# A change to a kernel

A Trainium2 kernel in Tile for eight cores. Each change is traced through the code before it is run; then its result is given, and at the end why.

## The reference

~~~python
import numpy as np
import jax
import jax.numpy as jnp
def _softmax(x, axis=-1):
    return jax.nn.softmax(x, axis=axis)
def _gelu(x):
    return jax.nn.gelu(x, approximate=True)
def _silu(x):
    return jax.nn.silu(x)
def _sigmoid(x):
    return jax.nn.sigmoid(x)
def _layernorm(x, axis=-1, eps=1e-05):
    m = jnp.mean(x, axis=axis, keepdims=True)
    v = jnp.var(x, axis=axis, keepdims=True)
    return (x - m) / jnp.sqrt(v + eps)
def _scatter_add(tgt, idx, src, axis=0):
    return tgt.at[idx].add(src)
def _segment_sum(src, seg, n):
    return jax.ops.segment_sum(src, seg, n)
kernel_name = 'mk_adaln_ffn_d1_seqx_r8_eb8bde'
def setup_float32(seed: int=0):
    np.random.seed(seed)
    _w = jnp.asarray
    def _rec_inputs():
        import jax
        import jax.numpy as jnp
        _rk = jax.random.key(0)
        x = -1.394e-06 + 0.9999 * jax.random.normal(jax.random.fold_in(_rk, 1), (128, 32, 256), jnp.float32)
        _lenS = 32 - jax.random.randint(jax.random.fold_in(_rk, 7), (128,), 0, max(1, 32 // 4) + 1, jnp.int32)
        _lenS2 = 32 - jax.random.randint(jax.random.fold_in(_rk, 8), (128,), 0, max(1, 32 // 4) + 1, jnp.int32)
        cond_2048 = -0.00499425 + 1.0058 * jax.random.normal(jax.random.fold_in(_rk, 11), (128, 256), jnp.float32)
        return (x, cond_2048)
    x, cond_2048 = _rec_inputs()
    def _L0_cond_setup():
        import jax, jax.numpy as jnp
        import numpy as np
        B, T, D = (16, 128, 256)
        key = jax.random.key(0)
        k0, k1, k2, k3 = jax.random.split(key, 4)
        scale = 1.0 / np.sqrt(D)
        return {'initial_state': jax.random.normal(k0, (B, D), jnp.float32), 'inputs': jax.random.normal(k1, (B, T, D), jnp.float32), 'W_ih': jax.random.normal(k2, (D, 3 * D), jnp.float32) * scale, 'W_hh': jax.random.normal(k3, (D, 3 * D), jnp.float32) * scale, 'b_ih': jnp.zeros((3 * D,), jnp.float32), 'b_hh': jnp.zeros((3 * D,), jnp.float32)}
    _L0_cond_all = _L0_cond_setup()
    _L0_cond_in = {k: v for k, v in _L0_cond_all.items() if k in ('W_ih', 'W_hh', 'b_ih', 'b_hh')}
    del _L0_cond_all
    def _L0_ffn_setup():
        import jax, jax.numpy as jnp
        import numpy as np
        GROUP_SIZE = 64
        def ternary_quant(w_fp32, g=GROUP_SIZE):
            w = w_fp32.astype(jnp.bfloat16)
            w_g = w.reshape(-1, g)
            scale = jnp.clip(jnp.mean(jnp.abs(w_g), axis=-1, keepdims=True), 1e-08, None)
            q = jnp.clip(jnp.round(w_g / scale), -1, 1)
            w_hat = (q * scale).reshape(w.shape)
            return w + jax.lax.stop_gradient(w_hat - w)
        def rms_norm(x):
            eps = jnp.finfo(x.dtype).eps.astype(jnp.float32)
            xf = x.astype(jnp.float32)
            inv = jax.lax.rsqrt(jnp.mean(xf * xf, axis=-1, keepdims=True) + eps)
            return (xf * inv).astype(x.dtype)
        key = jax.random.key(0)
        k1, k2, k3 = jax.random.split(key, 3)
        B, S, D = (2, 256, 256)
        H = 4 * D
        x = jax.random.normal(k1, (B, S, D), dtype=jnp.float32).astype(jnp.bfloat16)
        w_gate_up = jax.random.normal(k2, (2 * H, D), dtype=jnp.float32) * 0.02
        w_proj = jax.random.normal(k3, (D, H), dtype=jnp.float32) * 0.02
        return {'x': x, 'w_gate_up': w_gate_up, 'w_proj': w_proj}
    _L0_ffn_all = _L0_ffn_setup()
    _L0_ffn_in = {k: v for k, v in _L0_ffn_all.items() if k in ('w_gate_up', 'w_proj')}
    del _L0_ffn_all
    return {'x': x, 'cond_2048': cond_2048, 'L0_cond_W_ih': _L0_cond_in['W_ih'], 'L0_cond_W_hh': _L0_cond_in['W_hh'], 'L0_cond_b_ih': _L0_cond_in['b_ih'], 'L0_cond_b_hh': _L0_cond_in['b_hh'], 'L0_ffn_w_gate_up': _L0_ffn_in['w_gate_up'], 'L0_ffn_w_proj': _L0_ffn_in['w_proj']}
def reference_float32(x, cond_2048, L0_cond_W_ih, L0_cond_W_hh, L0_cond_b_ih, L0_cond_b_hh, L0_ffn_w_gate_up, L0_ffn_w_proj):
    import jax
    import jax.numpy as jnp
    def _L0_cond_ref(initial_state, inputs, W_ih, W_hh, b_ih, b_hh):
        import jax, jax.numpy as jnp
        import numpy as np
        B, T, D = (16, 128, 256)
        def cell(h, x):
            gi = x @ W_ih + b_ih
            gh = h @ W_hh + b_hh
            i_r, i_z, i_n = jnp.split(gi, 3, axis=-1)
            h_r, h_z, h_n = jnp.split(gh, 3, axis=-1)
            r = jax.nn.sigmoid(i_r + h_r)
            z = jax.nn.sigmoid(i_z + h_z)
            n = jnp.tanh(i_n + r * h_n)
            h_new = (1.0 - z) * n + z * h
            return (h_new, h_new)
        xs = jnp.swapaxes(inputs, 0, 1)
        _, hs = jax.lax.scan(cell, initial_state, xs)
        return jnp.swapaxes(hs, 0, 1)
    def _L0_ffn_ref(x, w_gate_up, w_proj):
        import jax, jax.numpy as jnp
        import numpy as np
        GROUP_SIZE = 64
        def ternary_quant(w_fp32, g=GROUP_SIZE):
            w = w_fp32.astype(jnp.bfloat16)
            w_g = w.reshape(-1, g)
            scale = jnp.clip(jnp.mean(jnp.abs(w_g), axis=-1, keepdims=True), 1e-08, None)
            q = jnp.clip(jnp.round(w_g / scale), -1, 1)
            w_hat = (q * scale).reshape(w.shape)
            return w + jax.lax.stop_gradient(w_hat - w)
        def rms_norm(x):
            eps = jnp.finfo(x.dtype).eps.astype(jnp.float32)
            xf = x.astype(jnp.float32)
            inv = jax.lax.rsqrt(jnp.mean(xf * xf, axis=-1, keepdims=True) + eps)
            return (xf * inv).astype(x.dtype)
        wq_gu = ternary_quant(w_gate_up)
        gu = jnp.einsum('bsd,hd->bsh', x, wq_gu)
        gate, up = jnp.split(gu, 2, axis=-1)
        h = jax.nn.silu(gate) * up
        hn = rms_norm(h)
        wq_p = ternary_quant(w_proj)
        return jnp.einsum('bsh,dh->bsd', hn, wq_p)
    x = x + _L0_ffn_ref(_L0_cond_ref(cond_2048, x, L0_cond_W_ih, L0_cond_W_hh, L0_cond_b_ih, L0_cond_b_hh), L0_ffn_w_gate_up, L0_ffn_w_proj)
    return x
_drawn_inputs = setup_float32
def setup_float32(seed=0):
    import zlib
    import numpy as np
    out = dict(_drawn_inputs(seed))
    spreads = {'L0_cond_b_ih': (0.0, 0.1), 'L0_cond_b_hh': (0.0, 0.1)}
    factors = {}
    for name, (base, spread) in spreads.items():
        noise = np.random.default_rng([zlib.crc32(name.encode()), seed]).standard_normal(out[name].shape)
        drawn = base * np.exp(spread * noise) if base else spread * noise
        out[name] = jnp.asarray(drawn.astype(out[name].dtype))
    for name, factor in factors.items():
        out[name] = (out[name] * factor).astype(out[name].dtype)
    return out
def setup_inputs():
    return {k: jnp.asarray(v).astype(jnp.bfloat16) for k, v in setup_float32(0).items()}
def reference(**inputs):
    out = reference_float32(**{k: v.astype(jnp.float32) for k, v in inputs.items()})
    return jax.tree.map(lambda v: v.astype(jnp.bfloat16), out)
~~~

## The kernel

This version passes the check below. Lines that stand in the diff are not repeated here, as marked.

~~~python
import concourse.bass as bass
import concourse.tile as tile
from concourse import mybir
F32 = mybir.dt.float32
BF = mybir.dt.bfloat16
ACTF = mybir.ActivationFunctionType
ALU = mybir.AluOpType
ET = mybir.EngineType
B, T, D, H = 16, 32, 256, 1024
EPS = 1.1920928955078125e-07
CORES = ("core_a", "core_b", "hbm")
def input_shard_spec():
    return {
        "x": (CORES, None, None),
        "cond_2048": (CORES, None),
        "L0_ffn_w_gate_up": (CORES, None),
        "L0_ffn_w_proj": (None, CORES),
    }
def kernel(tc, ins, outs):
    nc = tc.nc
    x, cond = ins["x"], ins["cond_2048"]
    w_ih, w_hh = ins["L0_cond_W_ih"], ins["L0_cond_W_hh"]
    b_ih, b_hh = ins["L0_cond_b_ih"], ins["L0_cond_b_hh"]
    w_gu, w_pj = ins["L0_ffn_w_gate_up"], ins["L0_ffn_w_proj"]
    out = outs[0]
    group = [list(range(8))]
    with (
        tc.sbuf_pool(name="const", bufs=1) as cp,
        tc.sbuf_pool(name="work", bufs=4) as wp,
        tc.psum_pool(name="ring", bufs=1) as rp,
        tc.psum_pool(name="psum", bufs=3) as pp,
    ):
        ident = cp.tile([128, 128], BF, name="ident")
        xt = [cp.tile([128, 256], BF, name=f"xt{c}") for c in range(4)]
        wih = cp.tile([128, 2, 768], BF, name="wih")
        whh_rz = cp.tile([128, 2, 512], BF, name="whh_rz")
        whh_n = cp.tile([128, 2, 256], BF, name="whh_n")
        whv = cp.tile([128, 2, 2, 256], BF, name="whv")
        ct = cp.tile([B, 256], BF, name="ct")
        bias = cp.tile([128, 128], BF, name="bias")
        wn = cp.tile([128, 12, 64], BF, name="wn")
        x2 = cp.tile([128, 2, T * B], BF, name="x2")
        x4 = cp.tile([128, 2, T * B], BF, name="x4")
        hT = cp.tile([128, 2, T * B], BF, name="hT")
        h0 = cp.tile([128, 2, B], BF, name="h0")
        H0 = cp.tile([128, 2, B], BF, name="H0")
        ws_gu = cp.tile([128, 512], BF, name="ws_gu")
        ws_pj = cp.tile([128, 256], BF, name="ws_pj")
        ev_gu = cp.tile([128, 8, 512], BF, name="ev_gu")
        ev_pj = cp.tile([128, 8, 256], BF, name="ev_pj")
        eye2 = cp.tile([128, 12], BF, name="eye2")
        selRZ = cp.tile([128, 2, 2, B], BF, name="selRZ")
        selN = cp.tile([128, 2, B, 2], BF, name="selN")
# ... lines 54 to 65 stand in the diff
        Zb = rp.tile([128, 16, 2, B], F32, name="Zb")
        spare = rp.tile([128, 512], F32, name="spare")
        Nb = [rp.tile([128, 8, 2, B, 2], F32, name=f"Nb{i}") for i in range(2)]
        nc.vector.memset(busy[:], 0.0)
        nc.vector.memset(bias[:], 0.0)
        def xsrc(t0, n):
            return x[:, t0 : t0 + n, :].rearrange("b t d -> t b d")
        def wsrc(w, lo, hi):
            return w[:, lo:hi].rearrange("(k p) n -> p k n", p=128)
        nc.sync.dma_start(out=wih[:], in_=wsrc(w_ih, 0, 768))
        nc.scalar.dma_start(out=ct[:], in_=cond[:, :])
        nc.gpsimd.dma_start(out=bias[6:12, :], in_=b_hh[:].rearrange("(m p) -> m p", p=128))
        nc.sync.dma_start(out=xt[0][:], in_=xsrc(0, 8))
        nc.scalar.dma_start(out=bias[0:6, :], in_=b_ih[:].rearrange("(m p) -> m p", p=128))
        nc.sync.dma_start(out=whh_rz[:], in_=wsrc(w_hh, 0, 512))
        nc.scalar.dma_start(out=whh_n[:], in_=wsrc(w_hh, 512, 768))
        nc.sync.dma_start(
            out=wn[:, 0:8, :].rearrange("p (a g) e -> p a (g e)", a=2),
            in_=w_gu[:, :].rearrange("(a p) d -> p a d", p=128),
        )
        nc.sync.dma_start(
            out=wn[:, 8:12, :].rearrange("p (a g) e -> p a (g e)", a=2),
            in_=w_pj[:, :].rearrange("(a p) h -> p a h", p=128),
        )
        for c in range(1, 4):
            nc.sync.dma_start(out=xt[c][:], in_=xsrc(8 * c, 8))
        for i, (t0, n) in enumerate(groups):
            if n == 8:
                xtail[i] = xt[t0 // 8]
            else:
                xtail[i] = cp.tile([n * B, 256], BF, name=f"xtail{i}")
                nc.sync.dma_start(out=xtail[i][:], in_=xsrc(t0, n))
        nc.vector.memset(warm[:], 0.0)
        nc.vector.memset(ident[:], 0.0)
        nc.vector.memset(eye2[:], 0.0)
        nc.scalar.activation(out=warm[:], in_=warm[:], func=ACTF.Silu)
        nc.gpsimd.affine_select(
            out=ident[:], in_=ident[:], compare_op=ALU.not_equal, fill=1.0,
            base=0, pattern=[[-1, 128]], channel_multiplier=1,
        )
        nc.gpsimd.affine_select(
# ... lines 107 to 113 stand in the diff
        def rows(lo, n):
            return eye2[:, lo : lo + n].unsqueeze(2).to_broadcast([128, n, B])
        nc.vector.tensor_tensor(out=selRZ[:].rearrange("p g m b -> p (g m) b"), in0=rows(0, 4), in1=rows(6, 4), op=ALU.add)
        nc.vector.tensor_copy(out=selN[:, :, :, 0], in_=rows(10, 2))
        nc.vector.scalar_tensor_tensor(out=selN[:, :, :, 1], in0=rows(4, 2), scalar=2.0, in1=rows(10, 2),
                                       op0=ALU.mult, op1=ALU.add)
        with (
            tc.collective(
                replica_groups=group,
                shared_outs=[ev_gu[:], ev_pj[:]] + [r[:] for r in recv],
                sems=2 + len(groups),
            ) as cc,
            tc.manual_schedule(engines={ET.PE, ET.Activation, ET.DVE, ET.Pool}),
        ):
            def mm(o, lhsT, rhs, start=False):
                nc.tensor.matmul(o, lhsT=lhsT, rhs=rhs, start=start, stop=False, skip_group_check=True)
            def keep_warm(cols):
                while cols > 0:
# ... lines 132 to 138 stand in the diff
                for k in range(2):
                    nc.tensor.transpose(p[:, k, :], xt[c][:, k * 128 : (k + 1) * 128], ident[:])
                return p
            def gi(g, t0, n, par=None, start=False):
                ts = slice(t0 * B, (t0 + n) * B)
                q = t0 % 16
                items = []
                for m in range(2):
                    for k in range(2):
                        def one(m=m, k=k):
                            w = wih[:, k, g * 256 + m * 128 : g * 256 + m * 128 + 128]
                            st = start and m == 0 and k == 0
                            if g == 2:
                                src = x4[:, k, ts].rearrange("p (t s b) -> p t s b", s=2, b=B)[:, :, par, :]
                                mm(Nb[par][:, q // 2 : (q + n) // 2, m, :, 1], w, src, start=st)
                            else:
                                src = x2[:, k, ts].rearrange("p (t b) -> p t b", b=B)
                                mm((Rb if g == 0 else Zb)[:, q : q + n, m, :], w, src, start=st)
                        items.append((max(32, n * B // (2 if g == 2 else 1)), one))
                return items
            def bias_mm(g, t0, n, par=None):
                q = t0 % 16
                if g == 2:
                    mm(Nb[par][:, q // 2 : (q + n) // 2].rearrange("p t m b s -> p t (m b s)"), bias[:],
                       selN[:].rearrange("p m b s -> p (m b s)").unsqueeze(1).to_broadcast([128, n // 2, 64]))
                else:
                    mm((Rb if g == 0 else Zb)[:, q : q + n].rearrange("p t m b -> p t (m b)"), bias[:],
                       selRZ[:, g].rearrange("p m b -> p (m b)").unsqueeze(1).to_broadcast([128, n, 32]))
            def refill(g, t0, n, par=None):
                q = t0 % 16
                if g == 2:
                    o = Nb[par][:, q // 2 : (q + n) // 2].rearrange("p t m b s -> p t (m b s)")
                    i = tN[:].rearrange("p m b s -> p (m b s)").unsqueeze(1).to_broadcast([128, n // 2, 64])
                else:
                    o = (Rb if g == 0 else Zb)[:, q : q + n].rearrange("p t m b -> p t (m b)")
                    i = tRZ[:, g].rearrange("p m b -> p (m b)").unsqueeze(1).to_broadcast([128, n, 32])
                nc.scalar.copy(o, i)
            def wb(g, half, m, k):
                ms = slice(m * 128, m * 128 + 128)
                if half:
                    return whv[:, k, 0 if g == 0 else 1, ms]
                if g == 2:
                    return whh_n[:, k, ms]
                return whh_rz[:, k, g * 256 + m * 128 : g * 256 + m * 128 + 128]
            def hr(t, half, v):
                for m in range(2):
                    for k in range(2):
                        mm(Rb[:, t % 16, m, :], wb(0, half, m, k), v[:, k, :])
            def hn(t, half, v):
                for m in range(2):
                    for k in range(2):
                        mm(Nb[t % 2][:, (t % 16) // 2, m, :, :], wb(2, half, m, k),
                           v[:, k, :].unsqueeze(2).to_broadcast([128, B, 2]))
            def hz(t, v):
                for m in range(2):
# ... lines 194 to 202 stand in the diff
                gr = [q for q, (g0, gn) in enumerate(groups) if g0 <= t0 < g0 + gn][0]
                off = (t0 - groups[gr][0]) * B
                st = {}
                def pe(a):
                    if a == 0:
                        st["g"] = pp.tile([128, 2, nj, nt], F32, name="g")
                    j = j0 + a
                    for s in range(2):
                        for k in range(2):
                            o = k * 256 + (j % 2) * 128
# ... lines 213 to 291 stand in the diff
                cc.remote_dma_broadcast_einops(recv[i][:], ot[:nt], remote_sem=cc.sems[2 + i],
# ... lines 293 to 310 stand in the diff
                        if q[0][0] > budget:
                            break
                        budget -= q[0][0]
                        q.pop(0)[1]()
                    else:
# ... lines 316 to 322 stand in the diff
            wq = cp.tile([128, 12, 64], BF, name="wq")
            qwork, qdone = [], []
# ... lines 325 to 338 stand in the diff
                    while qwork and qwork[0][0] == kind and cost + qcost[kind] <= budget:
                        i1 = qwork.pop(0)[1] + 1
                        cost += qcost[kind]
                    budget -= cost
                    q = slice(2 * i0, 2 * i1)
                    if kind == "red":
                        nc.vector.tensor_reduce(out=asum[:, q], in_=wn[:, q], axis=mybir.AxisListType.X, op=ALU.add,
                                                apply_absolute_value=True)
# ... lines 347 to 362 stand in the diff
                for k in range(2):
                    for a in range(2):
                        nc.tensor.transpose(p[:, k * 256 + a * 128 : k * 256 + a * 128 + 128],
                                            w[:, a * 256 + k * 128 : a * 256 + k * 128 + 128], ident[:])
                act_q.insert(0, (300, lambda: (nc.scalar.copy(ws_gu[:, 256:512], p[:, 256:512]),
                                               pool_q.append(lambda: wgather(0, ev_gu, ws_gu)))))
                act_q.insert(0, (300, lambda: nc.scalar.copy(ws_gu[:, 0:256], p[:, 0:256])))
            def quant_pj():
                p = pp.tile([128, 256], BF, name="g")
                w = wq[:].rearrange("p g e -> p (g e)")
                for a in range(2):
                    nc.tensor.transpose(p[:, a * 128 : a * 128 + 128], w[:, 512 + a * 128 : 640 + a * 128], ident[:])
                act_q.insert(0, (300, lambda: (nc.scalar.copy(ws_pj[:], p[:]),
                                               pool_q.append(lambda: wgather(1, ev_pj, ws_pj)))))
            def wgather(i, ev, ws):
                cc.remote_dma_broadcast_einops(ev[:], ws[:], remote_sem=cc.sems[i], repeat="R p f -> S p R f")
                cc.wait_inc(cc.sems[i], 16, acquire=[ev[:]])
            keep_warm(3584)
            pc = pp.tile([128, 2, B], BF, name="g")
            for k in range(2):
                nc.tensor.transpose(pc[:, k, :], ct[:, k * 128 : (k + 1) * 128], ident[:B, :B])
            nc.vector.tensor_scalar_mul(H0[:], pc[:], 2.0)
            nc.vector.tensor_copy(h0[:], pc[:])
            p0 = x_transpose(0)
            for lo, hi in ((0, 64), (64, 128)):
                nc.vector.tensor_scalar_mul(x2[:, :, lo:hi], p0[:, :, lo:hi], 2.0)
                nc.scalar.mul(out=x4[:, :, lo:hi], in_=p0[:, :, lo:hi], mul=4.0)
            def now(items):
                for _, f in items:
                    f()
            def quarter(c):
                t0 = 4 * c
                for g, par in ((0, None), (2, 0), (2, 1), (1, None)):
                    gi_q[par] += gi(g, t0, 4, par) + [(128, lambda g=g, par=par: bias_mm(g, t0, 4, par))]
            now(gi(0, 0, 4, start=True))
            now(gi(2, 0, 4, 0, start=True))
            now(gi(1, 0, 4, start=True))
            bias_mm(0, 0, 4)
            wt, queued = None, set()
            fill, refills, later = [], [], []
            h_prev = h0[:]
            u = v = None
            ob = None
            for t in range(T):
                Rt, Nt, Zt = Rb[:, t % 16], Nb[t % 2][:, (t % 16) // 2], Zb[:, t % 16]
                trt = tr[t % 2]
                if t == 0:
                    hr(0, False, H0)
                    bias_mm(2, 0, 4, 0)
                    hn(0, False, H0)
                    bias_mm(1, 0, 4)
                    hz(0, H0)
                else:
                    hr(t, False, u)
                    hn(t, False, u)
                    hz(t, Hs)
                nc.scalar.activation(out=trt[:, :, :, 1], in_=Rt, func=ACTF.Tanh, scale=0.25)
                if t == 1:
# ... lines 421 to 427 stand in the diff
                tz = wp.tile([128, 2, B], F32, name="tz")
                nc.scalar.activation(out=tz[:], in_=Zt, func=ACTF.Tanh, scale=0.25)
                if refills:
                    a = refills.pop(0)
                    refill(*a)
# ... lines 433 to 440 stand in the diff
                                               op1=ALU.mult, reverse0=True)
                Hs = hT[:, :, t * B : (t + 1) * B]
                nc.vector.scalar_tensor_tensor(out=Hs, in0=v[:], scalar=1.0 if t == 0 else 0.5, in1=u[:],
                                               op0=ALU.mult, op1=ALU.add)
                if t == 0:
                    now(gi(2, 0, 4, 1, start=True))
                    bias_mm(2, 0, 4, 1)
                    for f in (qsign, qabs):
                        act_q.extend([(305, lambda f=f, p=p: f(slice(4 * p, 4 * p + 4))) for p in range(3)])
                if t in (1, 4, 6):
                    quarter({1: 1, 4: 2, 6: 3}[t])
                if 3 <= t <= 5:
                    p = x_transpose(t - 2)
                    cs = slice((t - 2) * 128, (t - 1) * 128)
                    act_q.insert(0, (300, lambda cs=cs, p=p: nc.scalar.mul(out=x2[:, :, cs], in_=p[:], mul=2.0)))
                    act_q.insert(0, (300, lambda cs=cs, p=p: nc.scalar.mul(out=x4[:, :, cs], in_=p[:], mul=4.0)))
                if t == 7:
                    pt = pp.tile([128, 128], F32, name="g")
                    mm(pt[:, 0:64], bias[:], selN[:].rearrange("p m b s -> p (m b s)"), start=True)
                    mm(pt[:, 64:128], bias[:], selRZ[:].rearrange("p g m b -> p (g m b)"))
                    act_q.append((160, lambda: nc.scalar.copy(tN[:].rearrange("p m b s -> p (m b s)"), pt[:, 0:64])))
                    act_q.append((160, lambda: nc.scalar.copy(tRZ[:].rearrange("p g m b -> p (g m b)"), pt[:, 64:128])))
                if t >= 8 and t % 4 == 0 and t + 8 < T:
                    fill.extend([(0, t + 8, 4), (1, t + 8, 4), (2, t + 8, 4, 0), (2, t + 8, 4, 1)])
                for j, a in enumerate(fill):
                    if a[0] != 2 or a[3] == t % 2:
# ... lines 467 to 517 stand in the diff
~~~

## The check

Each version is built for the chip and then run in the instruction-level simulator with its race detector on. The run must end, and the outputs must be finite and agree with the reference within bounds. A version can fail by a data race, a semaphore race, a deadlock, NaN or inf, wrong values, a read of memory that it has not written, or a refusal by the build. The simulator fills memory that was never written with NaN and refuses most reads of bytes that still belong to an earlier tile. Tile gives a tile its slot at its first write; tiles of one tag take their slots in the order in which the code first writes them, while other ready work may be reordered; a deadlock over slots is found when the kernel is built.

## Change 1, to the kernel above

~~~diff
--- before.py
+++ after.py
@@ -54,12 +54,11 @@
         tRZ = cp.tile([128, 2, 2, B], F32, name="tRZ")
         tN = cp.tile([128, 2, B, 2], F32, name="tN")
         tr = [cp.tile([128, 2, B, 2], F32, name=f"tr{i}") for i in range(2)]
-        ones = cp.tile([128, 1], BF, name="ones")
         mhalf = cp.tile([128, 1], F32, name="mhalf")
         warm = cp.tile([128, 8], F32, name="warm")
         busy = cp.tile([128, 512], BF, name="busy")
-        pieces = [(4 * i, 4, 4) for i in range(7)] + [(28, 3, 4), (31, 1, 4)]
-        groups = [(0, 8), (8, 8), (16, 8), (24, 4), (28, 4)]
+        pieces = [(4 * i, 4, 4) for i in range(5)] + [(t0, 2, 8) for t0 in range(20, 30, 2)] + [(30, 2, 4)]
+        groups = [(0, 8), (8, 8), (16, 6), (22, 4), (26, 4), (30, 2)]
         recv = [cp.tile([128, n, 256], BF, name=f"recv{i}") for i, (_, n) in enumerate(groups)]
         xtail = {}
         Rb = rp.tile([128, 16, 2, B], F32, name="Rb")
@@ -107,7 +106,6 @@
             out=eye2[:], in_=eye2[:], compare_op=ALU.not_equal, fill=2.0,
             base=0, pattern=[[-1, 12]], channel_multiplier=1,
         )
-        nc.vector.memset(ones[:], 1.0 / H)
         nc.vector.memset(mhalf[:], -0.5)
         for i in range(2):
             nc.vector.memset(tr[i][:], 0.0)
@@ -132,7 +130,7 @@
                     n = min(cols, 256)
                     mm(spare[:, 0:n], busy[:, 0:128], busy[:, 0:n], start=True)
                     cols -= n
-            pe_q, act_q, dve_q, pool_q = [], [], [], []
+            unit_q, proj_q, act_q, dve_q, pool_q = [], [], [], [], []
             gi_q = {None: [], 0: [], 1: []}
             def x_transpose(c):
                 p = pp.tile([128, 2, 128], BF, name="g")
@@ -194,9 +192,11 @@
                     for k in range(2):
                         mm(Zb[:, t % 16, m, :], wb(1, False, m, k), v[:, k, :])
             hm = [cp.tile([128, 8, n * B], BF, name=f"hm{i}") for i, (_, n) in enumerate(groups)]
-            sq = [cp.tile([128, 8, n * B], BF, name=f"sq{i}") for i, (_, n) in enumerate(groups)]
             todo = [8 * n for _, n in groups]
             live = [0]
+            clock = [0]
+            def mm_ns(cols):
+                return max(26, cols * 0.515)
             def unit(i, j0):
                 t0, n, nj = pieces[i]
                 nt = n * B
@@ -213,79 +213,48 @@
                             mm(st["g"][:, s, a, :], ev_gu[:, 4 * s + j // 2, o : o + 128], hT[:, k, t0 * B : t0 * B + nt],
                                start=a == 0 and s == 0 and k == 0)
                     if a == nj - 1:
-                        act_q.append((60 + nj * nt * 0.84, b))
-                def b():
-                    sl = wp.tile([128, nj, nt], BF, name="sl")
-                    nc.scalar.activation(out=sl[:], in_=st["g"][:, 0], func=ACTF.Silu, scale=0.5)
-                    hj = hm[gr][:, j0 : j0 + nj, off : off + nt]
-                    def c():
-                        nc.vector.tensor_mul(hj, sl[:], st["g"][:, 1])
-                        live[0] -= 1
-                        if gr == len(groups) - 1:
-                            for j in range(j0, j0 + nj) if t0 == T - 1 else ():
-                                pe_q.append((300, lambda j=j: proj_last(j), j == 0))
-                        else:
-                            act_q.append((310, d))
-                    def d():
-                        nc.scalar.activation(out=sq[gr][:, j0 : j0 + nj, off : off + nt], in_=hj, func=ACTF.Square)
-                        todo[gr] -= nj * n
-                        if todo[gr] == 0:
-                            pe_q[0:0] = [(288, lambda j=j: proj(gr, j), j == 0) for j in range(8)]
-                    dve_q.append((70 + nj * nt * 1.04, c))
-                return [(4 * max(48, nt), lambda a=a: pe(a), a == 0) for a in range(nj)]
-            po = {}
-            def proj(i, j):
-                t0, n = groups[i]
-                nt = n * B
-                if j == 0:
-                    po[i] = pp.tile([128, 257], F32, name="g")
-                    for jj in range(8):
-                        mm(po[i][:nt, 256:257], sq[i][:, jj, :], ones[:], start=jj == 0)
-                p = po[i]
-                mm(p[:nt, 0:256], hm[i][:, j, :], ev_pj[:, j, :])
-                if j == 0:
+                        act_q.append((60 + nj * nt * 0.84, silu))
+                def silu():
+                    st["sl"] = wp.tile([128, nj, nt], BF, name="sl")
+                    nc.scalar.activation(out=st["sl"][:], in_=st["g"][:, 0], func=ACTF.Silu, scale=0.5)
+                    dve_q.append((66 + nj * nt * 1.04, mul, lambda: True))
+                def mul():
+                    nc.vector.tensor_mul(hm[gr][:, j0 : j0 + nj, off : off + nt], st["sl"][:], st["g"][:, 1])
+                    live[0] -= 1
+                    todo[gr] -= nj * n
+                    if todo[gr] == 0 and gr < len(groups) - 1:
+                        proj_q.extend(group_work(gr))
+                return [(4 * mm_ns(nt), lambda a=a: pe(a), a == 0) for a in range(nj)]
+            def group_work(i):
+                nt = groups[i][1] * B
+                g = {}
+                def gram(j, last=True):
+                    if j == 0:
+                        g["p"] = spare if i == len(groups) - 1 else pp.tile([128, 512], F32, name="g")
+                    mm(g["p"][:nt, 256 : 256 + nt], hm[i][:, j, :], hm[i][:, j, :], start=j == 0)
+                    if j == 7:
+                        dve_q.append((66 + nt * 1.04, e, lambda: True))
+                def proj(j):
+                    mm(g["p"][:nt, 0:256], hm[i][:, j, :], ev_pj[:, j, :])
+                    if j == 7:
+                        dve_q.append((396, f, lambda: "e" in g and clock[0] >= g["e"] + 2))
+                def e():
+                    g["e"] = clock[0]
+                    dg = wp.tile([128, 128], F32, name="dg")
                     ms = wp.tile([128, 1], F32, name="ms")
-                    inv = wp.tile([128, 1], F32, name="inv")
+                    g["inv"] = wp.tile([128, 1], F32, name="inv")
+                    nc.vector.tensor_tensor_reduce(
+                        out=dg[:nt, :nt], in0=g["p"][:nt, 256 : 256 + nt], in1=ident[:nt, :nt], scale=1.0 / H,
+                        scalar=4 * EPS, op0=ALU.mult, op1=ALU.add, accum_out=ms[:nt])
+                    nc.gpsimd.tensor_tensor(out=g["inv"][:nt], in0=ms[:nt], in1=mhalf[:nt], op=ALU.pow)
+                def f():
                     ot = wp.tile([128, 256], BF, name="ot")
-                    st = {"f": f"{i}"}
-                    def e():
-                        nc.vector.tensor_scalar_add(ms[:nt], p[:nt, 256:257], 4 * EPS)
-                        nc.gpsimd.tensor_tensor(out=inv[:nt], in0=ms[:nt], in1=mhalf[:nt], op=ALU.pow)
-                    po[i, "v"] = (inv, ot)
-                    dve_q.insert(0, (75, e))
-                if j == 7:
-                    inv, ot = po[i, "v"]
-                    def f(h):
-                        cs = slice(128 * h, 128 * h + 128)
-                        nc.vector.scalar_tensor_tensor(out=ot[:nt, cs], in0=p[:nt, cs], scalar=inv[:nt],
-                                                       in1=xtail[i][:nt, cs], op0=ALU.mult, op1=ALU.add)
-                        if h:
-                            live[0] -= 1
-                            pool_q.append(lambda: send(i, ot))
-                    dve_q.append((260, lambda: f(0)))
-                    dve_q.append((260, lambda: f(1)))
-            def proj_last(j):
-                i = len(groups) - 1
-                nt = groups[i][1] * B
-                if j == 0:
-                    po["p"] = pp.tile([128, 256], F32, name="g")
-                    po["q"] = pp.tile([128, nt], F32, name="g")
-                p, q = po["p"], po["q"]
-                mm(q[:nt, :], hm[i][:, j, :], hm[i][:, j, :], start=j == 0)
-                if j % 4 == 3:
-                    for jj in range(j - 3, j + 1):
-                        mm(p[:nt, :], hm[i][:, jj, :], ev_pj[:, jj, :], start=jj == 0)
-                if j == 7:
-                    dg = wp.tile([128, nt], F32, name="dg")
-                    ms = wp.tile([128, 1], F32, name="ms")
-                    inv = wp.tile([128, 1], F32, name="inv")
-                    ot = wp.tile([128, 256], BF, name="ot")
-                    nc.vector.tensor_tensor_reduce(out=dg[:nt], in0=q[:nt, :], in1=ident[:nt, :nt], scale=1.0 / H,
-                                                   scalar=4 * EPS, op0=ALU.mult, op1=ALU.add, accum_out=ms[:nt])
-                    nc.gpsimd.tensor_tensor(out=inv[:nt], in0=ms[:nt], in1=mhalf[:nt], op=ALU.pow)
-                    nc.vector.scalar_tensor_tensor(out=ot[:nt], in0=p[:nt, :], scalar=inv[:nt], in1=xtail[i][:nt],
-                                                   op0=ALU.mult, op1=ALU.add)
+                    nc.vector.scalar_tensor_tensor(out=ot[:nt], in0=g["p"][:nt, 0:256], scalar=g["inv"][:nt],
+                                                   in1=xtail[i][:nt], op0=ALU.mult, op1=ALU.add)
+                    live[0] -= 1
                     pool_q.append(lambda: send(i, ot))
+                return ([(mm_ns(nt), lambda j=j: gram(j), j == 0) for j in range(8)]
+                        + [(mm_ns(256), lambda j=j: proj(j), False) for j in range(8)])
             def send(i, ot):
                 t0, n = groups[i]
                 nt = n * B
@@ -293,18 +262,28 @@
                                                repeat="R (t b) f -> S (R b) t f", sizes={"t": n, "b": B})
                 cc.wait_inc(cc.sems[2 + i], 16, acquire=[recv[i][:]])
                 nc.sync.dma_start(out=out[:, t0 : t0 + n, :], in_=recv[i][:])
-            left = [sum(16 * 2 * n * B for _, n, _ in pieces[:7]) + 4 * 2304]
-            def run_pe(budget):
+            def run_pe(q, budget):
                 b0 = budget
-                while pe_q and budget > 0:
-                    cost, f, need = pe_q[0]
+                while q and budget >= q[0][0]:
+                    cost, f, need = q[0]
                     if need and live[0] >= 3:
                         break
-                    pe_q.pop(0)
+                    q.pop(0)
                     live[0] += need
                     f()
                     budget -= cost
                 return b0 - budget
+            def run_dve(budget):
+                i = 0
+                while i < len(dve_q):
+                    cost, f, ready = dve_q[i]
+                    if cost <= budget and ready():
+                        dve_q.pop(i)
+                        f()
+                        budget -= cost
+                    else:
+                        i += 1
+                clock[0] += 1
             def flush(q, budget=None):
                 while q:
                     if budget is not None:
@@ -316,7 +295,6 @@
                         q.pop(0)()
             asum = cp.tile([128, 12], F32, name="asum")
             sc = cp.tile([128, 12], BF, name="scl")
-            hf = cp.tile([128, 12], F32, name="hf")
             sg = cp.tile([128, 12, 64], BF, name="sg")
             aw = cp.tile([128, 12, 64], BF, name="aw")
             m1 = cp.tile([128, 12, 64], BF, name="m1")
@@ -325,14 +303,14 @@
             for part, lo, hi in ((0, 0, 4), (1, 4, 6)):
                 qwork += [("red", i) for i in range(lo, hi)] + [("scales", part)]
                 qwork += [("cmp", i) for i in range(lo, hi)] + [("mul", i) for i in range(lo, hi)]
-            qcost = {"red": 133, "scales": 80, "cmp": 133, "mul": 67}
+            qcost = {"red": 133, "scales": 140, "cmp": 133, "mul": 67}
             def bc(v, q):
                 return v[:, q].unsqueeze(2).to_broadcast([128, q.stop - q.start, 64])
             def qsign(q):
                 nc.scalar.activation(out=sg[:, q], in_=wn[:, q], func=ACTF.Sign)
             def qabs(q):
-                nc.scalar.activation(out=aw[:, q], in_=wn[:, q], func=ACTF.Abs)
-            def quant(budget):
+                nc.scalar.activation(out=aw[:, q], in_=wn[:, q], func=ACTF.Abs, scale=2.0)
+            def quant(budget, ready):
                 while qwork and budget >= 66 + qcost[qwork[0][0]]:
                     kind, i0 = qwork.pop(0)
                     cost, i1 = 66 + qcost[kind], i0 + 1
@@ -347,16 +325,15 @@
                     elif kind == "scales":
                         q = slice(0, 8) if i0 == 0 else slice(8, 12)
                         nc.vector.tensor_scalar(out=sc[:, q], in0=asum[:, q], scalar1=1.0 / 64, scalar2=1e-8, op0=ALU.mult, op1=ALU.max)
-                        nc.vector.tensor_scalar_mul(hf[:, q], sc[:, q], 0.5)
                         for p in range(q.start, q.stop, 4):
                             p = slice(p, p + 4)
                             nc.gpsimd.tensor_tensor(out=sg[:, p], in0=sg[:, p], in1=bc(sc, p), op=ALU.mult)
                     elif kind == "cmp":
-                        nc.vector.tensor_tensor(out=m1[:, q], in0=aw[:, q], in1=bc(hf, q), op=ALU.is_gt)
+                        nc.vector.tensor_tensor(out=m1[:, q], in0=aw[:, q], in1=bc(sc, q), op=ALU.is_gt)
                     else:
                         nc.vector.tensor_mul(wq[:, q], m1[:, q], sg[:, q])
                         if i1 in (4, 6):
-                            qdone.append(i1)
+                            qdone.append((ready, i1))
             def quant_gu():
                 p = pp.tile([128, 512], BF, name="g")
                 w = wq[:].rearrange("p g e -> p (g e)")
@@ -421,7 +398,7 @@
                     for g, w in ((0, whh_rz[:, :, 0:256]), (1, whh_n[:])):
                         nc.vector.tensor_scalar_mul(whv[:, :, g, :], w, 0.5)
                 elif t:
-                    quant(480) if qwork else flush(dve_q, 480)
+                    quant(460, t) if qwork else run_dve(425)
                 nc.vector.tensor_tensor_scan(
                     out=Nt.rearrange("p m b s -> p (m b s)"), data0=trt[:].rearrange("p m b s -> p (m b s)"),
                     data1=Nt.rearrange("p m b s -> p (m b s)"), initial=0.0, op0=ALU.mult, op1=ALU.add)
@@ -433,8 +410,10 @@
                     later.append((t + 2, a))
                 v = wp.tile([128, 2, B], BF, name="v")
                 nc.vector.scalar_tensor_tensor(out=v[:], in0=tz[:], scalar=1.0, in1=h_prev, op0=ALU.add, op1=ALU.mult)
-                if True:
-                    quant(210) if qwork else flush(dve_q, 270)
+                if qwork:
+                    quant(210, t + 1)
+                else:
+                    run_dve(215)
                 nc.scalar.activation(out=Nt[:, :, :, 1], in_=Nt[:, :, :, 1], func=ACTF.Tanh, scale=0.25)
                 u = wp.tile([128, 2, B], BF, name="u")
                 nc.vector.scalar_tensor_tensor(out=u[:], in0=tz[:], scalar=1.0, in1=Nt[:, :, :, 1], op0=ALU.subtract,
@@ -467,51 +446,61 @@
                         refills.append(a)
                         fill.pop(j)
                         break
-                if 4 in qdone:
-                    qdone.remove(4)
-                    wt = t
-                    quant_gu()
-                if 6 in qdone:
-                    qdone.remove(6)
-                    quant_pj()
+                while qdone and qdone[0][0] <= t:
+                    if qdone.pop(0)[1] == 4:
+                        wt = t
+                        quant_gu()
+                    else:
+                        quant_pj()
                 for i, (t0, n, nj) in enumerate(pieces):
                     if i not in queued and t >= t0 + n and wt is not None and t >= wt + 5:
                         queued.add(i)
                         for j0 in range(0, 8, nj):
-                            pe_q.extend(unit(i, j0))
+                            unit_q.extend(unit(i, j0))
                 while later and later[0][0] <= t:
                     a = later.pop(0)[1]
                     gi_q[a[3] if a[0] == 2 else None] += gi(*a)
                 spent = 0
                 def run_gi(q):
                     n = 0
-                    while q and spent + n < 500:
+                    while q and n < 300:
                         cost, f = q.pop(0)
                         f()
                         n += cost
                     return n
-                spent += run_gi(gi_q[(t + 1) % 2])
-                if t >= 29:
-                    spent += run_pe(1700 - spent)
-                else:
-                    n = run_pe(left[0] / (30 - t))
-                    left[0] -= n
-                    spent += n
-                    spent -= n
-                spent += run_gi(gi_q[None])
-                keep_warm(int(800 - spent - (0 if t >= 29 else n)))
+                spent += run_gi(gi_q[(t + 1) % 2]) * 0.515
+                spent += run_pe(unit_q, 900 - spent)
+                spent += run_pe(proj_q, 900 - spent)
+                spent += run_gi(gi_q[None]) * 0.515
+                if t + 1 < T:
+                    keep_warm(int(2 * (410 - spent)))
                 flush(act_q, 620)
                 flush(pool_q)
                 if t + 1 < T:
                     hr(t + 1, t > 0, v)
                     hn(t + 1, t > 0, v)
                 h_prev = Hs
-            for i, (t0, n, nj) in enumerate(pieces):
-                if i not in queued:
-                    for j0 in range(0, 8, nj):
-                        pe_q.extend(unit(i, j0))
-            while pe_q or act_q or dve_q or pool_q:
-                run_pe(2100)
-                flush(act_q, 1e9)
-                flush(dve_q, 1e9)
-                flush(pool_q)
+            i = len(pieces) - 1
+            assert not unit_q and len(queued) == i
+            for j0 in range(0, 8, pieces[i][2]):
+                for _, f, _ in unit(i, j0):
+                    f()
+            run_dve(215)
+            flush(act_q, 1e9)
+            run_pe(proj_q, 1e9)
+            last = group_work(len(groups) - 1)
+            for lo, hi in ((0, 4), (4, 8)):
+                nxt = [q for q in dve_q if q[1].__name__ == "mul"][0]
+                dve_q.remove(nxt)
+                nxt[1]()
+                for _, f, _ in last[lo:hi]:
+                    f()
+                if lo == 0:
+                    last[8][1]()
+            for _, f, _ in last[9:]:
+                f()
+            for _ in range(2):
+                clock[0] += 10
+                run_dve(1e9)
+            assert not dve_q and not any(gi_q.values())
+            flush(pool_q)
~~~

### Trace

1. Hunks in diff order.
 - Hunk 1: `ones` goes; `pieces` has 11 entries; `groups` has 6 (steps 8, 8, 6, 4, 4, 2). `recv`, `hm`, `xtail` and `sems=2 + len(groups)` follow.
 - Hunk 2: the memset of `ones` goes.
 - Hunk 3: `pe_q` splits into `unit_q` and `proj_q`.
 - Hunk 4: `sq` goes; `clock` and `mm_ns` come.
 - Hunk 5: `unit` gets `silu` and `mul`. `group_work` replaces `proj` and `proj_last`, with a [128,512] tile of tag "g" or `spare`.
 - Hunk 6: `run_pe` takes a queue; `run_dve` is new.
 - Hunks 7 to 9: `hf` goes, `aw` is scaled by 2, `qdone` carries a step.
 - Hunks 10 to 12: DVE budgets, the `qdone` loop, PE budgets, the tail.

2. Do pieces fit groups? Pieces start at 0, 4, 8, 12, 16 (n=4), at 20, 22, 24, 26, 28 (n=2, nj=8) and at 30 (n=2, nj=4). Group (16,6) holds 16 and 20; (22,4) holds 22 and 24; (26,4) holds 26 and 28; (30,2) holds 30. `todo` of 48 is 2·16+16, and of 32 is 16+16. Each reaches zero exactly. `xtail` for n=8 is `xt[0]` and `xt[1]`; the others get tiles of 96, 64, 64 and 32 rows, loaded by `xsrc(t0, n)`.

3. PSUM: `Rb`, `Zb`, `spare` and two `Nb` take 2 KiB each, five banks, and tag "g" has three slots. A unit tile has at most 2·4·64 or 2·8·32 = 512 floats, one bank. The group tile has 512 floats: product at 0:256, gram at 256:256+nt with nt at most 128. It fits.

4. Are the accumulation bits right with two sums in one bank? Only `gram(0)` has `start`. `proj(0)` follows it both in `group_work`'s list and in the tail, where `last[8][1]()` comes after grams 0 to 3. The Trainium skill (PSUM page) says that `first_mm` clears bits over the whole bank on the written quadrants, and that a later matmul overwrites where the bit is clear. Gram and product both write partitions 0:nt, and nt is 128, 96, 64 or 32, whole quadrants. So `proj(0)` overwrites and the rest add. In `spare`, `keep_warm` left bits set, but `gram(0)` of the last group clears them. `keep_warm` is last called at t=30.

5. Is the norm the same? `tensor_tensor_reduce` multiplies the gram by `ident`, scales by 1/H and starts at 4·EPS, the sum formerly made with `ones`. It has one PSUM input, one SBUF input and fp32 outputs, which is legal. `e` reads the bank that `proj` still writes; Tile orders two engines on one bank of a tile, and each access stands in one traced order.

6. Weights: `aw` is now |2w|, compared with bf16 `sc`; before, |w| was compared with 0.5·`sc` in fp32. Doubling is exact, so the result is equal. `asum` is taken from `wn`, so it is not doubled.

7. When does quantisation end? t=0: red 0. t=1: red 1. t=2: reds 2, 3 (332 of 460), then scales (206 of 210). t=3: cmps 0 to 2. t=4: cmp 3 and muls 0, 1 (199+200), then muls 2, 3 (200), giving `(5, 4)`. At t=5 `quant_gu` runs and `wt` is 5. t=5: reds 4, 5 and scales. t=6: cmps and muls, giving `(7, 6)`; `quant_pj` at t=7. The printed budget test gives these trips. The Sign and Abs jobs (305 each, two per 620) end at t=2, before the first cmp at t=3.

8. Do other "g" tiles crowd the slots? At t=5 the tiles of `x_transpose` and `quant_gu` are live; the latter's copies flush at t=5 (600), the former's at t=6. At t=7 `pt` and `quant_pj` flush 300+160+160 = 620, which fits exactly. Units start at t=10.

9. Does the smaller `run_gi` limit of 300 delay an input product past its step? `quarter(1)` at t=1: parity 0 and gate 0 go at t=1 (256, 384), parity 1 and gate 1 at t=2; step 4 needs them. `quarter(2)` goes at t=4 and 5 for step 8. Refills for t0=16 are popped at t=9 to 12, and their products go at t=11 to 14, before 16. For t0=28 they go at t=23 to 26. All arrive in time, and the queues empty.

10. Do the PE and DVE budgets suffice, with `live` at most 3? An nj=4 item costs 132, so six fit in 900 (or in 834 with parity work). The 425 call takes one `mul` (332) or one `f` (396).
 - t=10 to 13: units of pieces 0 to 2; `mul` at 11, 12, 13. `live` reaches 3.
 - t=14: fourth `mul`; group 0 starts. t=15: piece 2a and, in the 215 call, e0 (199). t=16: piece 2b. t=17: f0.
 - t=18, 19: piece 3; group 1 starts. t=20: e1. t=21, 22: piece 4. At t=22 piece 5 costs 8·104=832 of 834. t=23: its `mul`; group 2 starts. t=24: f1, e2.
 - t=25: piece 22. t=27: piece 24; group 3 starts. t=28: f2, e3. t=29: piece 26. t=30: f3, and piece 28's unit (832 of 900). t=31: its `mul`; group 4 starts with 8 grams and 4 products.
 Each new "g" write is traced after the `mul` or `f` that frees its slot. No ACT or DVE job behind a waiting PE write is needed for that slot, so no cycle arises.

11. The tail. `unit_q` is empty and `queued` holds 10 = `len(pieces) - 1`, so the assert holds. Two unit tiles plus group 4's make three slots. `run_dve(215)` runs e4 (133). The `silu` flush leaves two `mul`s; `run_pe` ends group 4 and adds f4. The loop finds exactly the two `mul` entries of piece 30, each before its grams. It uses `spare`, so no fourth slot is needed. With clock jumps, f4 and e5 run, then f5. The queue is empty, and all six sends are emitted.

12. `sl`, `ms`, `inv`, `dg` and `ot` have four slots each. At most three `sl` wait for `mul`, and at most two `inv` overlap. `dg` grows by some 2 KiB while `sq` frees 8 KiB. Sends of 96 and 32 rows give (R b)=128 and t=6 or 2, matching `recv`. The Trainium skill does not say what row counts the collective helper takes.

13. Forecast: no fault was followed to a failure. The riskiest new access is `e` reading the gram in the bank that `proj` still fills; it is closed by the bank order of Tile and by `start=j == 0` on the gram alone. Next is the slot count in the tail, closed by the count of three in step 11. What remains is the limits of the collective helper. A pass is expected.

Verdict before the run: it passes the check (chance of passing: 84 in 100).

### Result

The version passed the check.

## Why change 1 passed

A near version gave wrong values:

~~~text
AssertionError: relative error 2.947052e-01 > 2e-2
assert 0.2947052346658152 < 0.02
~~~

From that version to this one:

~~~diff
--- before.py
+++ after.py
@@ -464,5 +464,5 @@
                 def run_gi(q):
                     n = 0
-                    while q and spent + n < 500:
+                    while q and n < 300:
                         cost, f = q.pop(0)
                         f()
@@ -491,5 +491,7 @@
             last = group_work(len(groups) - 1)
             for lo, hi in ((0, 4), (4, 8)):
-                dve_q.pop(0)[1]()
+                nxt = [q for q in dve_q if q[1].__name__ == "mul"][0]
+                dve_q.remove(nxt)
+                nxt[1]()
                 for _, f, _ in last[lo:hi]:
                     f()
@@ -498,6 +500,7 @@
             for _, f, _ in last[9:]:
                 f()
-            clock[0] += 10
-            run_dve(1e9)
-            run_dve(1e9)
+            for _ in range(2):
+                clock[0] += 10
+                run_dve(1e9)
+            assert not dve_q and not any(gi_q.values())
             flush(pool_q)
~~~

The easiest break is work that the scheduler silently leaves queued. Two such spots separate the near version from this one.

First, `run_gi(gi_q[None])` runs after `run_pe`. With `spent + n < 500`, a PE share of 500 or more blocks it. Counted from the code, `spent` is about 791, 791, 857, 857 and 791 at t=11 to 15. Gate 0 and gate 1 products for t0=16, queued at t=11 and 12, are therefore not issued before step 16, and the recurrence uses Rb and Zb without them. With `n < 300` the four 64-cost items go in the step that queues them.

Second, `f` needs `clock[0] >= g["e"] + 2`, and `run_dve` adds 1 per call. In the near tail the last `e` runs in the first `run_dve(1e9)`, so the second sees only +1. The last `f` and its send stay queued. The loop with `clock[0] += 10` before each call releases them, and the assert makes any leftover in `dve_q` or `gi_q` visible.

Both rules come from the code. The message, a finite relative error of 0.2947, does not say how much each contributes; what `out` holds where nothing is sent is not printed. By the trace's count the pop change is inert here: the two `mul` entries already stand first.

The trace in hindsight. Steps 9 and 11 decided it. Step 9 placed the gate products at t=11 to 14 under the 300 limit; step 11 counted the clock jumps and the emptied queue. Neither said how narrow the margin was: one jump too few leaves the last `f` unrun. Step 12 is false in "`dg` grows by some 2 KiB": a slot goes from 64 to 128 fp32 values, 256 to 512 bytes, so four slots grow by 1 KiB. Step 12 left the collective helper's row limits open; the pass settles this for this simulator run only, not on a chip (not run).

To carry over. When a trace-time scheduler's budgets, readiness clocks or final drain change, count by hand that every queued item is issued before its consumer and that each queue is empty at the end, since a dropped item may raise no error of its own unless an assert checks it.
